# A change to a kernel

A Trainium2 kernel in raw Bass. Each change is traced through the code before it is run; then its result is given, and at the end why.

## The inputs

From the reference program:

~~~python
kernel_name = 'mk_adj_ffn_d4_adj_r2_d029d0'
~~~

The reference program's inputs, by name, type and shape:

~~~text
x: float32 [32, 256, 128]
adj: float32 [256, 256]
L0_gnn_W1: float32 [128, 128]
L0_gnn_b1: float32 [128]
L0_gnn_W2: float32 [128, 128]
L0_gnn_b2: float32 [128]
L0_ffn_gate_w: float32 [128, 8]
L0_ffn_gate_b: float32 [8]
L0_ffn_W1: float32 [8, 128, 256]
L0_ffn_b1: float32 [8, 256]
L0_ffn_W2: float32 [8, 256, 128]
L0_ffn_b2: float32 [8, 128]
L1_gnn_W1: float32 [256, 128]
L1_gnn_b1: float32 [256]
L1_gnn_g1: float32 [256]
L1_gnn_be1: float32 [256]
L1_gnn_W2: float32 [128, 256]
L1_gnn_b2: float32 [128]
L1_gnn_g2: float32 [128]
L1_gnn_be2: float32 [128]
L1_ffn_W_gat: float32 [128, 16]
L1_ffn_att_src: float32 [4, 4]
L1_ffn_att_dst: float32 [4, 4]
L1_ffn_b_gat: float32 [16]
L1_ffn_ln_gamma: float32 [16]
L1_ffn_ln_beta: float32 [16]
L1_ffn_W1: float32 [4, 128, 256]
L1_ffn_b1: float32 [4, 256]
L1_ffn_W2: float32 [4, 256, 128]
L1_ffn_b2: float32 [4, 128]
L1_ffn_edge_index: int32 [2, 524288]
L2_gnn_Wg0: float32 [128, 128]
L2_gnn_bg0: float32 [128]
L2_gnn_Wg1: float32 [128, 128]
L2_gnn_bg1: float32 [128]
L2_gnn_Wih: float32 [4, 512, 128]
L2_gnn_Whh: float32 [4, 512, 128]
L2_gnn_bih: float32 [4, 512]
L2_gnn_bhh: float32 [4, 512]
L2_ffn_router_w1: float32 [128, 64]
L2_ffn_router_b1: float32 [64]
L2_ffn_router_w2: float32 [64, 6]
L2_ffn_router_b2: float32 [6]
L2_ffn_expert_w1: float32 [6, 128, 128]
L2_ffn_expert_b1: float32 [6, 128]
L2_ffn_expert_w2: float32 [6, 128, 128]
L2_ffn_expert_b2: float32 [6, 128]
L2_ffn_expert_w3: float32 [6, 128, 128]
L2_ffn_expert_b3: float32 [6, 128]
L3_gnn_W_lin: float32 [128, 128]
L3_gnn_W_val: float32 [128, 128]
L3_gnn_a: float32 [4, 32]
L3_gnn_W_out: float32 [128, 128]
L3_gnn_src: int32 [256]
L3_gnn_dst: int32 [256]
L3_ffn_Wg: float32 [128, 8]
L3_ffn_bg: float32 [8]
L3_ffn_bias: float32 [8]
L3_ffn_W1: float32 [8, 128, 256]
L3_ffn_b1: float32 [8, 256]
L3_ffn_W2: float32 [8, 256, 128]
L3_ffn_b2: float32 [8, 128]
~~~

## The kernel

This version passes the check below. Parts that the changes do not touch are left out, as marked.

~~~python
from contextlib import ExitStack
import numpy as np
import concourse.bass as bass
from concourse import mybir
P = 128
B, N, D = 32, 256, 128
HALF = N // P
TOK = B * N
T = TOK // P
GRP = 4
NG = T // GRP
COLS = GRP * P
# ... lines 13 to 19 left out
AX = mybir.AxisListType
class Chain:
    def __init__(self, eng, sem, start=0):
        self.eng, self.sem, self.start, self.n = eng, sem, start, 0
    def __call__(self, ins, lag=0):
        self.free(ins)
        self.eng.wait_ge(self.sem, self.start + self.n - lag)
    def free(self, ins):
        self.n += 1
        ins.then_inc(self.sem, 1)
# ... lines 30 to 36 left out
    def sb(self, name, shape, dt=F32):
        return self.ctx.enter_context(self.nc.sbuf_tensor(f"{self.tag}_{name}", shape, dt))
# ... lines 39 to 42 left out
    def sems(self, *names):
        return [self.sem(n) for n in names]
# ... lines 45 to 50 left out
    g.ones = s.sb("ones", [P, P])
# ... lines 52 to 55 left out
    g.fidx = s.sb("fidx", [P, N])
# ... lines 57 to 82 left out
            def _(sp):
                src = x_in.rearrange("b (h p) d -> p (b h) d", p=P)
                sp.dma_start(g.x[:, 0:T // 2, :], src[:, 0:T // 2, :]).then_inc(loaded, 16)
                sp.dma_start(g.x[:, T // 2:T, :], src[:, T // 2:T, :]).then_inc(loaded, 16)
                sp.wait_ge(loaded, 32)
# ... lines 88 to 92 left out
            def _(sp):
                dst = out.rearrange("b (h p) d -> p (b h) d", p=P)
                sp.dma_start(dst[:, 0:T // 2, :], g.x[:, 0:T // 2, :]).then_inc(stored, 16)
                sp.dma_start(dst[:, T // 2:T, :], g.x[:, T // 2:T, :]).then_inc(stored, 16)
                sp.wait_ge(stored, 32)
# ... lines 98 to 106 left out
        ring = s.sb("ring", [P, 2, GRP, P]) if xn is None else None
        tp = s.ps("tp", [P, 2, COLS])
        stats_done, aggr_done, std_done, dve_step, norm_ready, dve_xn, act_xn, transposed, copied, loaded = s.sems(
            "stats_done", "aggr_done", "std_done", "dve_step", "norm_ready", "dve_xn", "act_xn", "transposed", "copied", "loaded")
# ... lines 111 to 115 left out
                def _(sp):
                    for dst, src in loads:
                        sp.dma_start(dst, src, allow_slow_non_contiguous=True).then_inc(loaded, 16)
                    sp.wait_ge(loaded, 16 * len(loads))
# ... lines 120 to 168 left out
    for sel, m, src in ((sel1, m1, l), (sel2, m2, tmp)):
# ... lines 170 to 187 left out
        rr = s.sb("rr", [P, T])
# ... lines 189 to 306 left out
        py = s.ps("py", [P, 2, GRP, P])
# ... lines 308 to 358 left out
    E, _, H = W1.shape
# ... lines 360 to 375 left out
            def _(sp):
                for dst, src in pairs:
                    sp.dma_start(dst, src, allow_slow_non_contiguous=True).then_inc(loaded, 16)
                sp.wait_ge(loaded, 16 * len(pairs))
# ... lines 380 to 385 left out
        py = s.ps("py", [P, 2, GRP, P])
# ... lines 387 to 450 left out
            def _(pe):
                for n, (dst, src) in enumerate(jobs):
                    if n >= 2:
                        pe.wait_ge(copied, n - 1)
                    q, p = dst.shape
                    nc.tensor.transpose(tp[0:q, n % 2, 0:p], src, g.ident[0:p, 0:p]).then_inc(turned, 1)
            @block.scalar
            def _(act):
                for n, (dst, src) in enumerate(jobs):
                    act.wait_ge(turned, n + 1)
                    q, p = dst.shape
                    nc.scalar.activation(dst, tp[0:q, n % 2, 0:p], ACT.Copy).then_inc(copied, 1)
# ... lines 463 to 478 left out
            def _(act):
                with act.Fori(0, NG // 4) as quad:
                    for j in range(4):
                        i = quad * 4 + j
                        act.wait_ge(summed, i + 1)
                        nc.scalar.activation(outT[:, bass.ds(quad * (4 * COLS) + j * COLS, COLS)], acc[:, j, :],
                                             func).then_inc(moved, 1)
def linear_T(nc, g, tag, ins, W, outs, func, bias):
    K, M = len(ins), len(outs)
    with Scope(nc, tag) as s:
# ... lines 489 to 491 left out
        with nc.Block() as block:
# ... lines 493 to 505 left out
            def _(act):
                with act.Fori(0, NG // per) as turn:
                    for j in range(per):
                        cols = bass.ds(turn * (per * COLS) + j * COLS, COLS)
                        for m in range(M):
                            act.wait_ge(done, turn * 4 + j * M + m + 1)
                            nc.scalar.activation(outs[m][:, cols], acc[:, j * M + m, :], func,
                                                 bias=bias[:, m:m + 1]).then_inc(moved, 1)
def to_tokens(nc, g, tag, inT, W, bias, dst, add=False):
# ... lines 515 to 561 left out
            def _(dve):
                for i in range(B // GRP):
                    dve.wait_ge(done, i + 1)
                    for nh in range(HALF):
                        dst = xv[:, bass.ts(i, GRP), nh, :]
                        last = nc.vector.tensor_tensor(dst, dst, acc[:, i % 2, nh, :, :], ALU.add)
                    last.then_inc(added, 1)
# ... lines 569 to 576 left out
        stats_done, aggr_done, std_done, dve_step, affine_ready, applied = s.sems(
            "stats_done", "aggr_done", "std_done", "dve_step", "affine_ready", "applied")
# ... lines 579 to 624 left out
        dve_step, deg_done, root_done, diag_done, row_done = s.sems("dve_step", "deg_done", "root_done", "diag_done", "row_done")
# ... lines 626 to 647 left out
            def _(act):
                act.wait_ge(deg_done, 1)
                nc.scalar.activation(dinv[:, :], dinv[:, :], ACT.Sqrt).then_inc(root_done, 1)
            @block.tensor
            def _(pe):
                pe.wait_ge(diag_done, HALF)
                for h in range(HALF):
                    last = nc.tensor.matmul(drow[:, bass.ts(h, P)], g.ones[:, :], tmp[:, h, 0:P], start=True, stop=True)
                last.then_inc(row_done, 1)
def lstm_skips(nc, g, tag, hT, WihT, WhhT, bias):
    MAXW = B * (N // 2)
    with Scope(nc, tag) as s:
# ... lines 660 to 665 left out
        gates_mm, gates_act, cell_done, tanh_done, state_done, dve_step = s.sems(
# ... lines 667 to 669 left out
        for p in range(1, 5):
            bb = {1: 2, 2: 4, 3: 4, 4: 8}[p]
# ... lines 672 to 675 left out
        for n, (p, st, b0, bb) in enumerate(work):
            start_of[(p, st, b0)] = n
        def view(buf, n):
            p, st, b0, bb = work[n]
            nw = N // p
            return buf[:, b0 * nw:(b0 + bb) * nw]
        def nodes(n, st):
            p, _, b0, bb = work[n]
# ... lines 684 to 687 left out
        def last_writer(n):
            p, st, b0, bb = work[n]
# ... lines 690 to 694 left out
        with nc.Block() as block:
# ... lines 696 to 712 left out
            def _(act):
                def tanh_cell(n):
                    act.wait_ge(cell_done, n + 1)
                    src = view(cst, n) if work[n][0] > 1 else wide(fc[:, n % 2, :], n)
                    nc.scalar.activation(wide(tc_[:, n % 2, :], n), src, ACT.Tanh).then_inc(tanh_done, 1)
                for n, (p, st, b0, bb) in enumerate(work):
# ... lines 719 to 721 left out
                    for k, f in enumerate((ACT.Sigmoid, ACT.Sigmoid, ACT.Tanh, ACT.Sigmoid)):
                        last = nc.scalar.activation(wide(gt[:, n % 2, k, :], n), wide(acc[:, n % 2, k, :], n), f,
                                                    bias=bias[:, p - 1, k:k + 1])
# ... lines 725 to 729 left out
            def _(dve):
                link = Chain(dve, dve_step)
                def cell(n):
                    p, st, b0, bb = work[n]
# ... lines 734 to 742 left out
                def state(n):
                    p, st, b0, bb = work[n]
# ... lines 745 to 759 left out
def sum_bias(nc, tag, a, b):
    with Scope(nc, tag) as s:
        summed = s.sem("summed")
        with nc.Block() as block:
            @block.vector
            def _(dve):
                nc.vector.tensor_tensor(a, a, b, ALU.add).then_inc(summed, 1)
def lstm_weights(nc, g, tag, Wih, Whh, bih, bhh, WihT, WhhT, bias):
    NP, G4, _ = Wih.shape
# ... lines 769 to 781 left out
HEADS, EXP = 4, 4
HE = HEADS * EXP
ROWS = HE + HEADS
SUB = 8
SHIFT_ROOM = 70.0
def leaky(nc, link, out, z, slope=0.2):
    link(nc.vector.scalar_tensor_tensor(out, z, slope, z, ALU.mult, ALU.max))
def gat_scores(nc, g, tag, xnT, W_gat, att_src, att_dst, b_gat, ln_g, ln_b, edges, scores):
    EDG = edges.shape[1]
    C = EDG // P
    LAST = TOK - 1
    TURN = 2 * SUB
# ... lines 794 to 797 left out
    with Scope(nc, tag) as s:
        rows = s.sb("rows", [P, T, ROWS])
# ... lines 800 to 806 left out
        with Scope(nc, tag + "n") as n:
# ... lines 808 to 815 left out
            (loaded, h_done, dve_step, top_done, topall_done, rows_done, stored, last_loaded, exp_in,
             exp_out) = n.sems("loaded", "h_done", "dve_step", "top_done", "topall_done", "rows_done", "stored",
                               "last_loaded", "exp_in", "exp_out")
            with nc.Block() as block:
                @block.sync
                def _(sp):
# ... lines 822 to 824 left out
                    sp.dma_start(table_s.rearrange("(t p) c -> p t c", p=P), rows[:, :, :]).then_inc(stored, 16)
# ... lines 826 to 829 left out
                def _(pe):
                    for t in range(T):
                        last = nc.tensor.matmul(ph[:, t, :], xnT[:, bass.ts(t, P)], W_gat, start=True, stop=True)
                    last.then_inc(h_done, 1)
                @block.gpsimd
                def _(pool):
                    pool.wait_ge(top_done, 1)
                    nc.gpsimd.partition_all_reduce(topall[:, :], top[:, :], P, bass.bass_isa.ReduceOp.max).then_inc(topall_done, 1)
# ... lines 838 to 869 left out
                def _(act):
                    for k, w in enumerate((wself, wlast)):
                        act.wait_ge(exp_in, k + 1)
                        nc.scalar.activation(w[:, :, :], w[:, :, :], ACT.Exp).then_inc(exp_out, 1)
        with Scope(nc, tag + "e") as e:
            src = e.sb("src", [P, C + TURN], I32)
# ... lines 876 to 881 left out
            with Scope(nc, tag + "k") as k:
# ... lines 883 to 885 left out
                loaded, dve_step, cnt_done, cntall_done = k.sems("loaded", "dve_step", "cnt_done", "cntall_done")
                with nc.Block() as block:
                    @block.sync
                    def _(sp):
                        sp.dma_start(src[:, 0:C], edges[0, :].rearrange("(p c) -> p c", p=P)).then_inc(loaded, 16)
                        sp.dma_start(dst[:, 0:C], edges[1, :].rearrange("(p c) -> p c", p=P)).then_inc(loaded, 16)
# ... lines 892 to 917 left out
                    def _(pool):
                        pool.wait_ge(cnt_done, 1)
                        nc.gpsimd.partition_all_reduce(cntall[:, :], cnt[:, :], P, bass.bass_isa.ReduceOp.max).then_inc(cntall_done, 1)
            with Scope(nc, tag + "p") as k:
# ... lines 922 to 927 left out
                (marks, dve_step, rep_done, zero_done, hot_ready, hot_used, hist_done) = k.sems(
                    "marks", "dve_step", "rep_done", "zero_done", "hot_ready", "hot_used", "hist_done")
                with nc.Block() as block:
                    @block.gpsimd
                    def _(pool):
                        nc.gpsimd.iota(rep[:, :, :], [[1, P], [0, TURN]], base=0, channel_multiplier=0,
                                       allow_small_or_imprecise_dtypes=True).then_inc(rep_done, 1)
                        nc.gpsimd.memset(zeros[:, :], 0.0).then_inc(zero_done, 1)
                    @block.vector
                    def _(dve):
                        kf = key[:, :].bitcast(F32)
                        pf = packed[:, :].bitcast(F32)
                        STEPS = 6
# ... lines 941 to 950 left out
                        with dve.Fori(0, C // (2 * TURN)) as i:
                            for j in range(2):
# ... lines 953 to 956 left out
                                nc.vector.tensor_tensor(ohh[:, j, :, :], rep[:, 0:T, :],
                                                        dhigh[:, cols].unsqueeze(1).to_broadcast([P, T, TURN]),
                                                        ALU.is_equal).then_inc(hot_ready, 1)
# ... lines 960 to 974 left out
            with Scope(nc, tag + "s") as k:
# ... lines 976 to 986 left out
                (marks, dve_step, split_done, idx_ready, exp_in, exp_out, hot_ready, hot_used,
                 sums_done, loop_step) = k.sems("marks", "dve_step", "split_done", "idx_ready", "exp_in", "exp_out",
                                                "hot_ready", "hot_used", "sums_done", "loop_step")
                gathered = k.sems("gathered0", "gathered1")
                load = lambda eng: eng.value_load(turns_i[0:1, 0:1], min_val=1, max_val=C // TURN)
                with nc.Block() as block:
                    @block.vector
                    def _(dve):
# ... lines 995 to 1008 left out
                        STEPS = 2 * (4 + 2 * SUB)
# ... lines 1010 to 1058 left out
                    def _(act):
                        turns = load(act)
                        with act.Fori(0, turns) as i:
                            for j in range(2):
                                act.wait_ge(exp_in, i * 2 + j + 1)
                                nc.scalar.activation(ex[:, j, :, :], ex[:, j, :, :], ACT.Exp).then_inc(exp_out, 1)
# ... lines 1065 to 1083 left out
        with Scope(nc, tag + "f") as f:
            num = f.sb("num", [P, T, HEADS, EXP])
            den = f.sb("den", [P, T, HEADS])
# ... lines 1087 to 1090 left out
            loaded, dve_step, root_in, root_out = f.sems("loaded", "dve_step", "root_in", "root_out")
            with nc.Block() as block:
                @block.sync
                def _(sp):
                    for k, src_v in enumerate((b_gat, ln_g, ln_b)):
                        sp.dma_start(vec[:, k, :], src_v.partition_broadcast(P)).then_inc(loaded, 16)
                @block.scalar
                def _(act):
                    act.wait_ge(root_in, 1)
                    nc.scalar.activation(v[:, :], v[:, :], ACT.Sqrt, bias=g.eps5[:, :], scale=1.0 / HE).then_inc(root_out, 1)
                @block.vector
                def _(dve):
                    link = Chain(dve, dve_step)
                    flat = lambda x: x[:, :, :, :].rearrange("p t h e -> p t (h e)")
# ... lines 1105 to 1128 left out
                    dve.sem_inc(root_in, 1)
                    dve.wait_ge(root_out, 1)
# ... lines 1131 to 1137 left out
def edge_attention(nc, g, tag, W_lin, W_val, a, W_out, src, dst):
# ... lines 1139 to 1141 left out
    with Scope(nc, tag) as s:
# ... lines 1143 to 1155 left out
        with Scope(nc, tag + "i") as k:
            pa = k.ps("pa", [P, EC, N])
            tmp = k.sb("tmp", [P, EC, N])
            loaded, zeroed, dve_step, hot_done, gathered, log_in, log_out, amat_loaded = k.sems(
                "loaded", "zeroed", "dve_step", "hot_done", "gathered", "log_in", "log_out", "amat_loaded")
            with nc.Block() as block:
# ... lines 1162 to 1194 left out
                def _(pe):
                    pe.wait_ge(hot_done, 1)
                    for c in range(EC):
                        for h in range(HALF):
                            last = nc.tensor.matmul(pa[:, c, :], hot_n[:, 0, h, bass.ts(c, P)], g.adj[:, h, :],
                                                    start=(h == 0), stop=(h == HALF - 1))
                    last.then_inc(gathered, 1)
                @block.scalar
                def _(act):
                    act.wait_ge(log_in, 1)
                    nc.scalar.activation(lg[:, :], lg[:, :], ACT.Ln, bias=eps8[:, :]).then_inc(log_out, 1)
# ... lines 1206 to 1217 left out
        with Scope(nc, tag + "m") as k:
# ... lines 1219 to 1229 left out
            (dve_step, leaky_done, dots_done, sc_done, turned, exp_in, exp_out, ex_turned, ex_copied, sum_done,
             loop_step) = k.sems("dve_step", "leaky_done", "dots_done", "sc_done", "turned", "exp_in", "exp_out",
                                 "ex_turned", "ex_copied", "sum_done", "loop_step")
            JT = 16
            with nc.Block() as block:
                @block.vector
                def _(dve):
# ... lines 1237 to 1248 left out
                    STEPS = JT + 1
# ... lines 1250 to 1270 left out
                def _(act):
                    act.wait_ge(exp_in, 1)
                    nc.scalar.activation(ex[:, :], ex[:, :], ACT.Exp).then_inc(exp_out, 1)
# ... lines 1274 to 1296 left out
LEVELS = 5
POINTS = 39
PASSES = 3
EPS = 2.0 ** -24
LARGE = 2.0 ** 50
def laplacian(nc, g, tag, Bm):
    with Scope(nc, tag) as s:
# ... lines 1304 to 1307 left out
        half = s.sb("half", [P, HALF])
        drow = s.ps("drow", [P, N])
        dve_step, deg_done, root_done, diag_done, row_done = s.sems("dve_step", "deg_done", "root_done", "diag_done", "row_done")
        with nc.Block() as block:
# ... lines 1312 to 1341 left out
            def _(act):
                act.wait_ge(deg_done, 1)
                nc.scalar.activation(dinv[:, :], dinv[:, :], ACT.Sqrt).then_inc(root_done, 1)
            @block.tensor
            def _(pe):
                pe.wait_ge(diag_done, HALF)
                for h in range(HALF):
                    last = nc.tensor.matmul(drow[:, bass.ts(h, P)], g.ones[:, :], tmp[:, h, 0:P], start=True, stop=True)
                last.then_inc(row_done, 1)
def tridiagonalise(nc, g, tag, Bm, As, VV):
    STRIP = 32
    with Scope(nc, tag) as s:
# ... lines 1354 to 1360 left out
        sq = s.sb("sq", [P, N])
# ... lines 1362 to 1375 left out
        (masks, zeroed, init, marks, dstep, x_ready, squared, root_done, v_ready, av_done, row_done) = s.sems(
            "masks", "zeroed", "init", "marks", "dstep", "x_ready", "squared", "root_done", "v_ready", "av_done", "row_done")
        columns = ((below, ALU.is_gt, 0), (sub, ALU.is_equal, -1), (eye, ALU.is_equal, 0))
        rows = ((stair, ALU.is_gt, 1 - N), (hot, ALU.is_equal, -N))
# ... lines 1380 to 1382 left out
        with nc.Block() as block:
# ... lines 1384 to 1417 left out
            def _(act):
                for first, end, hs, c0 in phases:
                    times = unroll(first, end)
                    with act.Fori(first // times, end // times) as turn:
                        for u in range(times):
# ... lines 1423 to 1429 left out
                            nc.scalar.activation(w["root"], w["n2"], ACT.Sqrt).then_inc(root_done, 1)
            @block.vector
            def _(dve):
# ... lines 1433 to 1456 left out
                for first, end, hs, c0 in phases:
                    STEPS = 21 + 3 * len(hs)
                    W = N - c0
                    h0 = hs[0]
                    base = count
                    times = unroll(first, end)
                    with dve.Fori(first // times, end // times) as turn:
                        for u in range(times):
# ... lines 1465 to 1467 left out
                            at, nxt = bass.ds(i, 1), bass.ds(i + 1, 1)
# ... lines 1469 to 1507 left out
def apply_reflections(nc, g, tag, VV, X):
    SQUARINGS = 7
    with Scope(nc, tag) as s:
        VT = s.sb("VT", [P, HALF, N])
        L = s.sb("L", [P, HALF, P])
# ... lines 1513 to 1515 left out
        G = s.sb("G", [P, HALF, P])
# ... lines 1517 to 1524 left out
        mm_done, dve_step, low_done, ready = s.sems("mm_done", "dve_step", "low_done", "ready")
        with nc.Block() as block:
            @block.gpsimd
            def _(pool):
                nc.gpsimd.affine_select(out=low[:, :], in_=g.ones[:, :], compare_op=ALU.is_gt, fill=0.0, base=0,
                                        pattern=[[-1, P]], channel_multiplier=1).then_inc(low_done, 1)
# ... lines 1531 to 1610 left out
def tridiagonal_rows(nc, g, tag, As, dL, eL):
    with Scope(nc, tag) as s:
# ... lines 1613 to 1615 left out
        masks, zeroed, picked, rows_done, dve_step = s.sems("masks", "zeroed", "picked", "rows_done", "dve_step")
        with nc.Block() as block:
            @block.gpsimd
            def _(pool):
                for k in range(2):
                    nc.gpsimd.affine_select(out=pick[:, k, :, :], in_=As[:, :, :], compare_op=ALU.is_equal, fill=0.0,
                                            base=-k, pattern=[[P, HALF], [-1, N]], channel_multiplier=1).then_inc(picked, 1)
            @block.tensor
            def _(pe):
                pe.wait_ge(picked, 2)
                for k in range(2):
                    for h in range(HALF):
                        last = nc.tensor.matmul(row[:, k, :], g.ones[:, :], pick[:, k, h, :], start=(h == 0), stop=(h == 1))
                last.then_inc(rows_done, 1)
# ... lines 1630 to 1646 left out
def eigenvalues(nc, g, tag, dL, eL, lam):
    F = HALF * POINTS
    INNER = 17
    with Scope(nc, tag) as s:
# ... lines 1651 to 1654 left out
        ne2 = s.sb("ne2", [P, N])
# ... lines 1656 to 1660 left out
        part = s.sb("part", [P, F])
# ... lines 1662 to 1671 left out
        dve_step, kk_done, sums_done, total_done = s.sems("dve_step", "kk_done", "sums_done", "total_done")
        with nc.Block() as block:
            @block.gpsimd
            def _(pool):
                nc.gpsimd.iota(kk[:, :], [[0, HALF], [1, POINTS]], base=1, channel_multiplier=0,
                               allow_small_or_imprecise_dtypes=True).then_inc(kk_done, 1)
                nc.gpsimd.iota(kk0[:, :], [[1, F]], base=1, channel_multiplier=F,
                               allow_small_or_imprecise_dtypes=True).then_inc(kk_done, 1)
            @block.tensor
            def _(pe):
                pe.wait_ge(sums_done, 1)
                nc.tensor.matmul(total[:, :], g.ones[:, :], sums[:, :], start=True, stop=True).then_inc(total_done, 1)
            @block.vector
            def _(dve):
# ... lines 1686 to 1700 left out
                STEPS = 4 * INNER - 2 + 11
                TURNS = (N - 1) // INNER
                for turn in range(PASSES):
# ... lines 1704 to 1713 left out
                    base = link.n
                    with dve.Fori(0, TURNS) as j:
# ... lines 1716 to 1733 left out
                        inner.free(tt(cnt[:, :], cnt[:, :], part[:, :], ALU.add))
                        inner(nc.vector.tensor_copy(pos[:, 0, :], pos[:, INNER, :]))
                        assert inner.n == STEPS, inner.n
                    link.n = base + STEPS * TURNS
                    if turn == 0:
                        for k in range(0, N, J):
                            wide = [P, J, F]
                            link(tt(below[:, :, :], cnt[:, :].unsqueeze(1).to_broadcast(wide),
                                    g.fidx[:, k:k + J].unsqueeze(2).to_broadcast(wide), ALU.is_le))
                            link(nc.vector.tensor_reduce(sums[:, k:k + J], below[:, :, :], AX.X, ALU.add))
                        dve.sem_inc(sums_done, 1)
                        dve.wait_ge(total_done, 1)
                        for c in range(HALF):
                            part_c = diag[:, bass.ts(c, P)]
                            link(tt(part_c, total[:, bass.ts(c, P)], g.ident[:, :], ALU.mult))
                            link(nc.vector.tensor_reduce(up[:, c:c + 1], part_c, AX.X, ALU.add))
                    else:
                        by_c = cnt[:, :].rearrange("p (c k) -> p c k", c=HALF)
                        link(tt(by_c, by_c, g.pidx[:, :].unsqueeze(2).to_broadcast(per_c), ALU.is_le))
                        link(nc.vector.tensor_reduce(up[:, :], by_c, AX.X, ALU.add))
                    link(stt(lo[:, :], up[:, :], h[:, :], lo[:, :], ALU.mult, ALU.add))
                link(stt(lam[:, :], h[:, :].to_broadcast([P, HALF]), 0.5, lo[:, :], ALU.mult, ALU.add))
def eigenvectors(nc, g, tag, dL, eL, lam, V):
    L5 = LEVELS
# ... lines 1758 to 1771 stand in the diff
        m = s.sb("m", [P, HALF])
        co = s.sb("co", [P, L5, HALF, N])
        za = s.sb("za", [P, L5, HALF, N])
# ... lines 1775 to 1780 stand in the diff
        top = s.sb("top", [P, 1])
        limit = s.sb("limit", [P, 1])
        big = s.sb("big", [P, HALF])
        sg = s.sb("sg", [P, HALF])
        here = s.sb("here", [P, HALF])
# ... lines 1786 to 1916 stand in the diff
                link(tt(gam[:, :, :], gam[:, :, :], hot[:, :, :], ALU.subtract))
                link(stt(gam[:, :, :], gam[:, :, :], -1.0, gam[:, :, :], ALU.mult, ALU.max))
                link(nc.vector.tensor_reduce(m[:, :], gam[:, :, :], AX.X, ALU.min))
                wide = [P, HALF, N]
                link(ts(rev[:, :], g.fidx[:, :], -1.0, float(N), ALU.mult, ALU.add))
                link(tt(hot[:, :, :], gam[:, :, :], m[:, :].unsqueeze(2).to_broadcast(wide), ALU.is_equal))
# ... lines 1923 to 1944 stand in the diff
                z = za
                link(ts(z[:, :, :, :], z[:, :, :, :], 1e15, -1e15, ALU.min, ALU.max))
                link(tt(zb[:, :, :, :], z[:, :, :, :], z[:, :, :, :], ALU.mult))
                nc.vector.tensor_reduce(rn[:, :, :], zb[:, :, :, :], AX.X, ALU.add).then_inc(norm_in, 1)
                dve.wait_ge(norm_out, 1)
                link(nc.vector.reciprocal(rn[:, :, :], rn[:, :, :]))
                link(ts(sg[:, :], z[:, 0, :, 0], 0.0, 2.0, ALU.is_ge, ALU.mult))
                link(ts(sg[:, :], sg[:, :], -1.0, parity[:, :], ALU.add, ALU.mult))
                dve.wait_ge(top_out, 1)
                link(ts(limit[:, :], psum_top[:, :], 1.0, 8 * EPS / 2 ** 0.5, ALU.add, ALU.mult))
                for L in range(L5 - 2, -1, -1):
                    size = N >> L
                    tears = 1 << L
                    left, right = slice(size // 2 - 1, N, size), slice(size // 2, N, size)
                    e = eL[:, L, left]
                    many = [P, HALF, tears]
                    a, b = w1[:, :, 0:tears], w2[:, :, 0:tears]
                    link(stt(ae[:, 0:tears], e, -1.0, e, ALU.mult, ALU.max))
                    link(tt(a, z[:, L + 1, :, left], z[:, L + 1, :, right], ALU.add))
                    link(tt(a, a, ae[:, 0:tears].unsqueeze(1).to_broadcast(many), ALU.mult))
                    link(nc.vector.tensor_reduce(big[:, :], a, AX.X, ALU.add))
                    link(stt(big[:, :], big[:, :], -1.0, big[:, :], ALU.mult, ALU.max))
                    link(tt(big[:, :], big[:, :], rn[:, L + 1, :], ALU.mult))
# ... lines 1968 to 1981 left out
def back_and_refine(nc, g, tag, Bm, VV, V, U, UT):
    with Scope(nc, tag) as s:
        X = s.sb("X", [P, HALF, N])
# ... lines 1985 to 1999 left out
        mm_done, copied, dve_step = s.sems("mm_done", "copied", "dve_step")
# ... lines 2001 to 2065 left out
def laplacian_vectors(nc, g, tag, U, UT):
    with Scope(nc, tag) as s:
# ... lines 2068 to 2070 left out
        dL = s.sb("dL", [P, LEVELS, N])
        eL = s.sb("eL", [P, LEVELS, N])
        lam = s.sb("lam", [P, HALF])
# ... lines 2074 to 2235 left out
~~~

## The check

Each version is built for the chip and then run in the instruction-level simulator with its race detector on. The run must end, and the outputs must be finite and agree with the reference within bounds. A version can fail by a data race, a semaphore race, a deadlock, NaN or inf, wrong values, a read of memory that it has not written, or a refusal by the build. The simulator fills memory that was never written with NaN and refuses most reads of bytes that still belong to an earlier tile.

## Change 1, to the kernel above

~~~diff
--- before.py
+++ after.py
@@ -1758,14 +1758,13 @@
     BLK = N >> (LEVELS - 1)
     PAIRS = BLK - 1
     SWEEPS = N // BLK
-    ALL = [P, N + 1, 2, L5, HALF]
+    ALL = [P, N, 2, L5, HALF]
     with Scope(nc, tag) as s:
         q = s.sb("q", ALL)
-        ne2 = s.sb("ne2", [P, N + 1, 2, L5])
-        INNER = BLK
-        ring = s.sb("ring", [P, INNER + 1, 2, L5, HALF])
-        win = s.sb("win", [P, INNER, 2, L5])
-        rq = s.sb("rq", [P, 2, L5, HALF])
+        rq = s.sb("rq", ALL)
+        ne2 = s.sb("ne2", [P, N, 2, L5])
+        step = s.sb("step", [P, 2, L5, HALF])
+        nl = s.sb("nl", [P, HALF])
         gam = s.sb("gam", [P, HALF, N])
         hot = s.sb("hot", [P, HALF, N])
         rev = s.sb("rev", [P, N])
@@ -1775,6 +1774,7 @@
         zb = s.sb("zb", [P, L5, HALF, N])
         rn = s.sb("rn", [P, L5, HALF])
         ae = s.sb("ae", [P, N])
+        sqe = s.sb("sqe", [P, 2, N])
         se = s.sb("se", [P, N])
         w1 = s.sb("w1", [P, HALF, 8])
         w2 = s.sb("w2", [P, HALF, 8])
@@ -1786,131 +1786,178 @@
         psum_top = s.ps("psum_top", [P, 1])
         parity = s.sb("parity", [P, 1])
         dq = s.sb("dq", [P, BLK])
-        eq = s.sb("eq", [P, PAIRS])
+        eq = s.sb("eq", [P, PAIRS, 2])
         keep = s.sb("keep", [P, PAIRS])
         last = s.sb("last", [P, PAIRS])
         picks = s.sb("picks", [P, 3, PAIRS])
         pk = s.sb("pk", [P, 3])
-        names = ["l", "rte", "sig0", "root", "sign", "den", "sig", "gam0", "gam1", "p", "c", "s0", "s1", "r", "ri", "t", "u", "ci", "ci2", "hit"]
+        wide_w = s.sb("wide_w", [P, BLK])
+        G = s.sb("G", [P, BLK])
+        rr = s.sb("rr", [P, BLK, 2])
+        ri = s.sb("ri", [P, PAIRS, 2])
+        sn = s.sb("sn", [P, PAIRS])
+        dn = s.sb("dn", [P, PAIRS])
+        names = ["l", "rte", "root", "half", "sig0", "sq0", "rti", "sign", "den", "nsig", "p", "num", "z", "rp", "hit"]
         row = s.sb("row", [P, len(names)])
         v = {n: row[:, k:k + 1] for k, n in enumerate(names)}
-        dve_step, top_in, top_out, root_in, root_out, norm_in, norm_out = s.sems(
-            "dve_step", "top_in", "top_out", "root_in", "root_out", "norm_in", "norm_out")
-        with nc.Block() as block:
+        (dve_step, pivot_step, squares, ne2_set, nl_set, filled, top_in, top_out, rte_in, rte_out, root_in, root_out, norm_in,
+         norm_out) = s.sems("dve_step", "pivot_step", "squares", "ne2_set", "nl_set", "filled", "top_in", "top_out", "rte_in",
+                            "rte_out", "root_in", "root_out", "norm_in", "norm_out")
+        with nc.Block() as block:
+            @block.gpsimd
+            def _(pool):
+                for L in range(L5):
+                    if L >= 2:
+                        pool.wait_ge(ne2_set, 2 * (L - 1))
+                    a = sqe[:, L % 2, :]
+                    nc.gpsimd.tensor_tensor(a, eL[:, L, :], eL[:, L, :], ALU.mult).then_inc(squares, 1)
+                    pool.wait_ge(squares, 2 * L + 1)
+                    nc.gpsimd.tensor_scalar(a, a, -1.0, -1e-30, ALU.mult, ALU.min).then_inc(squares, 1)
+                    pool.wait_ge(squares, 2 * L + 2)
+                    nc.gpsimd.tensor_scalar(ne2[:, 1:N, 0, L], sqe[:, L % 2, 0:N - 1], LARGE * LARGE, None, ALU.mult).then_inc(ne2_set, 1)
+                    nc.gpsimd.tensor_scalar(ne2[:, 0:N, 1, L], sqe[:, L % 2, ::-1], LARGE * LARGE, None, ALU.mult).then_inc(ne2_set, 1)
             @block.tensor
             def _(pe):
                 pe.wait_ge(top_in, 1)
                 nc.tensor.matmul(psum_top[:, :], g.ones[:, :], top[:, :], start=True, stop=True).then_inc(top_out, 1)
             @block.scalar
             def _(act):
-                with act.Fori(0, SWEEPS) as k:
-                    act.wait_ge(root_in, k * 2 + 1)
-                    nc.scalar.activation(v["rte"], v["rte"], ACT.Sqrt).then_inc(root_out, 1)
-                    act.wait_ge(root_in, k * 2 + 2)
-                    nc.scalar.activation(v["root"], v["root"], ACT.Sqrt).then_inc(root_out, 1)
+                def roots(k):
+                    act.wait_ge(rte_in, k + 1)
+                    nc.scalar.activation(v["rte"], v["rte"], ACT.Sqrt).then_inc(rte_out, 1)
+                    act.wait_ge(root_in, k + 1)
+                    nc.scalar.activation(v["root"], v["sq0"], ACT.Sqrt, bias=g.ones[:, 0:1]).then_inc(root_out, 1)
+                act.wait_ge(nl_set, 1)
+                for L in range(L5):
+                    for c in range(HALF):
+                        for a, d in enumerate((dL[:, L, :], dL[:, L, ::-1])):
+                            nc.scalar.activation(q[:, :, a, L, c], d, ACT.Identity, scale=LARGE, bias=nl[:, c:c + 1]).then_inc(filled, 1)
+                for k in range(SWEEPS):
+                    roots(k)
                 act.wait_ge(norm_in, 1)
                 nc.scalar.activation(rn[:, :, :], rn[:, :, :], ACT.Sqrt).then_inc(norm_out, 1)
             @block.vector
             def _(dve):
                 tt, ts, stt = nc.vector.tensor_tensor, nc.vector.tensor_scalar, nc.vector.scalar_tensor_tensor
                 link = Chain(dve, dve_step)
+                ts(nl[:, :], lam[:, :], -LARGE, None, ALU.mult).then_inc(nl_set, 1)
                 tt(top[:, :], lam[:, 1:2], g.ident[:, P - 1:P], ALU.mult).then_inc(top_in, 1)
-                link(nc.vector.memset(q[:, N, :, :, :], 1.0))
-                link(nc.vector.memset(ne2[:, N, :, :], -1.0))
-                link(nc.vector.memset(ne2[:, 0, 0, :], -1.0))
-                for L in range(L5):
-                    for c in range(HALF):
-                        link(ts(q[:, 0:N, 0, L, c], dL[:, L, :], lam[:, c:c + 1], LARGE, ALU.subtract, ALU.mult))
-                        link(ts(q[:, 0:N, 1, L, c], dL[:, L, ::-1], lam[:, c:c + 1], LARGE, ALU.subtract, ALU.mult))
-                    link(stt(ae[:, :], eL[:, L, :], -1.0, eL[:, L, :], ALU.mult, ALU.mult))
-                    link(ts(ae[:, :], ae[:, :], -1e-30, LARGE * LARGE, ALU.min, ALU.mult))
-                    link(nc.vector.tensor_copy(ne2[:, 1:N, 0, L], ae[:, 0:N - 1]))
-                    link(nc.vector.tensor_copy(ne2[:, 0:N, 1, L], ae[:, ::-1]))
-                link(stt(q[:, 0, :, :, :], q[:, 0, :, :, :], 0.0, q[:, 0, :, :, :], ALU.is_equal, ALU.add))
-                link(nc.vector.tensor_copy(ring[:, 0, :, :, :], q[:, 0, :, :, :]))
+                def pivots(r, part):
+                    if r == N - 1 and part > 0:
+                        return
+                    if r == 0 and part == 0:
+                        dve.wait_ge(filled, 2 * L5 * HALF)
+                        dve.wait_ge(ne2_set, 2 * L5)
+                        stt(q[:, 0, :, :, :], q[:, 0, :, :, :], 0.0, q[:, 0, :, :, :], ALU.is_equal, ALU.add).then_inc(pivot_step, 1)
+                    dve.wait_ge(pivot_step, 4 * r + part + 1)
+                    if part == 0:
+                        nc.vector.reciprocal(rq[:, r, :, :, :], q[:, r, :, :, :]).then_inc(pivot_step, 1)
+                    elif part == 1:
+                        tt(step[:, :, :, :], rq[:, r, :, :, :], ne2[:, r + 1, :, :].unsqueeze(3).to_broadcast([P, 2, L5, HALF]),
+                           ALU.mult).then_inc(pivot_step, 1)
+                    elif part == 2:
+                        tt(q[:, r + 1, :, :, :], q[:, r + 1, :, :, :], step[:, :, :, :], ALU.add).then_inc(pivot_step, 1)
+                    else:
+                        nxt = q[:, r + 1, :, :, :]
+                        stt(nxt, nxt, 0.0, nxt, ALU.is_equal, ALU.add).then_inc(pivot_step, 1)
                 e = eL[:, LEVELS - 1, 0:PAIRS]
-                link(ts(dq[:, :], dL[:, LEVELS - 1, 0:BLK], 1.0, None, ALU.add))
-                link(tt(eq[:, :], e, e, ALU.mult))
+                link(nc.vector.memset(eq[:, :, :], 0.0))
+                link.free(ts(dq[:, :], dL[:, LEVELS - 1, 0:BLK], 1.0, None, ALU.add))
+                link.free(tt(eq[:, :, 0], e, e, ALU.mult))
                 link(nc.vector.memset(parity[:, :], 1.0))
-                base = link.n
-                PRE, PER = 26, 17
-                STEPS = 2 + PRE + PER * PAIRS - 1 + 3 + 5
-                with dve.Fori(0, SWEEPS) as k:
-                    link = Chain(dve, dve_step, k * STEPS + base)
-                    rows = bass.ds(k * INNER + 1, INNER)
-                    link.free(ts(ring[:, 1:INNER + 1, :, :, :].rearrange("p n a l c -> p (n a l c)"),
-                                 q[:, rows, :, :, :].rearrange("p n a l c -> p (n a l c)"), 1.0, None, ALU.mult))
-                    link(ts(win[:, :, :, :].rearrange("p n a l -> p (n a l)"),
-                            ne2[:, rows, :, :].rearrange("p n a l -> p (n a l)"), 1.0, None, ALU.mult))
-                    link(tt(keep[:, :], dq[:, 0:PAIRS], dq[:, 1:BLK], ALU.mult))
-                    link(stt(keep[:, :], keep[:, :], -1.0, keep[:, :], ALU.mult, ALU.max))
-                    link(stt(keep[:, :], keep[:, :], EPS * EPS, eq[:, :], ALU.mult, ALU.is_lt))
-                    link(tt(eq[:, :], eq[:, :], keep[:, :], ALU.mult))
-                    link(tt(last[:, :], keep[:, :], g.fidx[:, 1:BLK], ALU.mult))
-                    link(nc.vector.tensor_reduce(v["l"], last[:, :], AX.X, ALU.max))
+                r = 0
+                for k in range(SWEEPS):
+                    def between(n):
+                        if k > 0:
+                            pivots(r + n // 4, n % 4)
+                    sq = eq[:, :, 0]
+                    link.free(tt(keep[:, :], dq[:, 0:PAIRS], dq[:, 1:BLK], ALU.mult))
+                    between(0)
+                    dve.wait_ge(dve_step, link.n)
+                    link.free(stt(keep[:, :], keep[:, :], -1.0, keep[:, :], ALU.mult, ALU.max))
+                    between(1)
+                    dve.wait_ge(dve_step, link.n)
+                    link.free(stt(keep[:, :], keep[:, :], EPS * EPS, sq, ALU.mult, ALU.is_lt))
+                    between(2)
+                    dve.wait_ge(dve_step, link.n)
+                    link.free(tt(last[:, :], keep[:, :], g.fidx[:, 1:BLK], ALU.mult))
+                    link.free(tt(sq, sq, keep[:, :], ALU.mult))
+                    dve.wait_ge(dve_step, link.n - 1)
+                    link.free(nc.vector.tensor_reduce(v["l"], last[:, :], AX.X, ALU.max))
+                    between(3)
+                    dve.wait_ge(dve_step, link.n)
                     link(ts(last[:, :], g.fidx[:, 1:BLK], v["l"], None, ALU.is_equal))
-                    for j, src in enumerate((eq[:, :], dq[:, 0:PAIRS], dq[:, 1:BLK])):
-                        link(tt(picks[:, j, :], src, last[:, :], ALU.mult))
-                    link(nc.vector.tensor_reduce(pk[:, :], picks[:, :, :], AX.X, ALU.add))
-                    ts(v["rte"], pk[:, 0:1], 1e-36, None, ALU.max).then_inc(root_in, 1)
-                    dve.wait_ge(root_out, k * 2 + 1)
-                    link(nc.vector.reciprocal(v["ri"], v["rte"]))
-                    link(ts(v["sig0"], pk[:, 1:2], pk[:, 2:3], 0.5, ALU.subtract, ALU.mult))
-                    link(tt(v["sig0"], v["sig0"], v["ri"], ALU.mult))
-                    link(tt(v["root"], v["sig0"], v["sig0"], ALU.mult))
-                    ts(v["root"], v["root"], 1.0, None, ALU.add).then_inc(root_in, 1)
+                    for j, src in enumerate((sq, dq[:, 0:PAIRS], dq[:, 1:BLK])):
+                        link.free(tt(picks[:, j, :], src, last[:, :], ALU.mult))
+                    dve.wait_ge(dve_step, link.n)
+                    link.free(nc.vector.tensor_reduce(pk[:, :], picks[:, :, :], AX.X, ALU.add))
+                    between(4)
+                    dve.wait_ge(dve_step, link.n)
+                    ts(v["rte"], pk[:, 0:1], 1e-36, None, ALU.max).then_inc(rte_in, 1)
+                    link.free(ts(v["half"], pk[:, 1:2], pk[:, 2:3], 0.5, ALU.subtract, ALU.mult))
+                    between(5)
+                    dve.wait_ge(rte_out, k + 1)
+                    link(nc.vector.reciprocal(v["rti"], v["rte"]))
+                    link.free(tt(v["sig0"], v["half"], v["rti"], ALU.mult))
+                    between(6)
+                    dve.wait_ge(dve_step, link.n)
+                    tt(v["sq0"], v["sig0"], v["sig0"], ALU.mult).then_inc(root_in, 1)
                     link(ts(v["sign"], v["sig0"], 0.0, 2.0, ALU.is_ge, ALU.mult))
-                    dve.wait_ge(root_out, k * 2 + 2)
-                    link(stt(v["den"], v["sign"], -1.0, v["root"], ALU.add, ALU.mult))
-                    link(tt(v["den"], v["den"], v["sig0"], ALU.add))
+                    link.free(ts(v["sign"], v["sign"], -1.0, None, ALU.add))
+                    between(7)
+                    dve.wait_ge(dve_step, link.n)
+                    dve.wait_ge(root_out, k + 1)
+                    link(stt(v["den"], v["root"], v["sign"], v["sig0"], ALU.mult, ALU.add))
                     link(nc.vector.reciprocal(v["den"], v["den"]))
-                    link(tt(v["den"], v["den"], v["rte"], ALU.mult))
-                    link(tt(v["sig"], pk[:, 2:3], v["den"], ALU.subtract))
-                    link(tt(v["gam0"], dq[:, 0:1], v["sig"], ALU.subtract))
-                    link(stt(v["hit"], v["gam0"], 0.0, keep[:, 0:1], ALU.is_gt, ALU.mult))
-                    link(ts(v["hit"], v["hit"], -2.0, 1.0, ALU.mult, ALU.add))
-                    link(tt(parity[:, :], parity[:, :], v["hit"], ALU.mult))
-                    link(tt(v["p"], v["gam0"], v["gam0"], ALU.mult))
+                    link(stt(v["nsig"], v["den"], v["rte"], pk[:, 2:3], ALU.mult, ALU.subtract))
+                    link(ts(wide_w[:, :], dq[:, :], v["nsig"], None, ALU.add))
+                    link.free(tt(v["p"], wide_w[:, 0:1], wide_w[:, 0:1], ALU.mult))
+                    link.free(tt(v["z"], eq[:, 0, 0:1], wide_w[:, 0:1], ALU.mult))
+                    link.free(nc.vector.tensor_copy(G[:, 0:1], wide_w[:, 0:1]))
+                    link.free(stt(v["hit"], wide_w[:, 0:1], 0.0, keep[:, 0:1], ALU.is_gt, ALU.mult))
+                    if k > 0:
+                        r += 2
                     for i in range(PAIRS):
-                        bb, g0, g1 = eq[:, i:i + 1], v[f"gam{i % 2}"], v[f"gam{(i + 1) % 2}"]
-                        sn, sn_old = v[f"s{i % 2}"], v[f"s{(i + 1) % 2}"]
-                        link.free(ts(v["r"], v["p"], bb, 1e-37, ALU.add, ALU.add))
-                        link(nc.vector.reciprocal(rq[:, :, :, :], ring[:, i, :, :, :]), lag=1)
-                        link.free(nc.vector.reciprocal(v["ri"], v["r"]))
-                        if i > 0:
-                            link.free(tt(eq[:, i - 1:i], sn_old, v["r"], ALU.mult))
-                        dve.wait_ge(link.sem, link.start + link.n - (2 if i > 0 else 1))
-                        link(tt(rq[:, :, :, :], rq[:, :, :, :],
-                                win[:, i, :, :].unsqueeze(3).to_broadcast([P, 2, L5, HALF]), ALU.mult), lag=2 if i > 0 else 1)
-                        link.free(stt(v["c"], v["p"], 1e-37, v["ri"], ALU.add, ALU.mult))
-                        link(tt(sn, bb, v["ri"], ALU.mult), lag=2)
-                        link(tt(ring[:, i + 1, :, :, :], ring[:, i + 1, :, :, :], rq[:, :, :, :], ALU.add), lag=2)
-                        link(ts(v["ci"], v["c"], 1e-30, None, ALU.max), lag=1)
-                        pivot = ring[:, i + 1, :, :, :]
-                        link(stt(pivot, pivot, 0.0, pivot, ALU.is_equal, ALU.add), lag=3)
-                        link.free(tt(v["t"], sn, g0, ALU.mult))
-                        link(ts(v["u"], dq[:, i + 1:i + 2], v["sig"], v["c"], ALU.subtract, ALU.mult), lag=3)
-                        link(nc.vector.reciprocal(v["ci2"], v["ci"]), lag=1)
-                        link.free(tt(g1, v["u"], v["t"], ALU.subtract))
-                        link(stt(dq[:, i:i + 1], dq[:, i + 1:i + 2], g0, v["t"], ALU.add, ALU.add), lag=1)
-                        link(stt(v["p"], g1, g1, v["ci2"], ALU.mult, ALU.mult), lag=1)
-                        link(tt(dq[:, i:i + 1], dq[:, i:i + 1], v["u"], ALU.subtract), lag=1)
-                    link(nc.vector.reciprocal(rq[:, :, :, :], ring[:, PAIRS, :, :, :]))
-                    link(tt(eq[:, PAIRS - 1:PAIRS], v[f"s{(PAIRS - 1) % 2}"], v["p"], ALU.mult))
-                    link(tt(rq[:, :, :, :], rq[:, :, :, :],
-                            win[:, PAIRS, :, :].unsqueeze(3).to_broadcast([P, 2, L5, HALF]), ALU.mult))
-                    link(tt(dq[:, PAIRS:BLK], v["sig"], v[f"gam{PAIRS % 2}"], ALU.add))
-                    link(tt(ring[:, INNER, :, :, :], ring[:, INNER, :, :, :], rq[:, :, :, :], ALU.add))
-                    pivot = ring[:, INNER, :, :, :]
-                    link(stt(pivot, pivot, 0.0, pivot, ALU.is_equal, ALU.add))
-                    link(ts(q[:, rows, :, :, :].rearrange("p n a l c -> p (n a l c)"),
-                            ring[:, 1:INNER + 1, :, :, :].rearrange("p n a l c -> p (n a l c)"), 1.0, None, ALU.mult))
-                    link(nc.vector.tensor_copy(ring[:, 0, :, :, :], ring[:, INNER, :, :, :]))
-                    assert link.n == STEPS, (link.n, STEPS)
-                link = Chain(dve, dve_step)
-                link.n = base + STEPS * SWEEPS
-                flat = q[:, 0:N, :, :, :].rearrange("p n a l c -> p (n a l c)")
-                link(ts(flat, flat, 1e37, -1e37, ALU.min, ALU.max))
+                        more = r < N and (k > 0 or i >= 6)
+                        dve.wait_ge(dve_step, link.n)
+                        link.free(ts(rr[:, i, :], eq[:, i, :], v["p"], 1e-37, ALU.add, ALU.add))
+                        if more:
+                            pivots(r, 0)
+                        dve.wait_ge(dve_step, link.n)
+                        link.free(nc.vector.reciprocal(ri[:, i, :], rr[:, i, :]))
+                        link.free(stt(v["num"], wide_w[:, i + 1:i + 2], rr[:, i, 1:2], v["z"], ALU.mult, ALU.subtract))
+                        if more:
+                            pivots(r, 1)
+                        if i == 0:
+                            link.free(ts(v["hit"], v["hit"], -2.0, 1.0, ALU.mult, ALU.add))
+                        dve.wait_ge(dve_step, link.n)
+                        link.free(tt(G[:, i + 1:i + 2], v["num"], ri[:, i, 0:1], ALU.mult))
+                        link.free(ts(v["rp"], ri[:, i, 1:2], rr[:, i, 0:1], 1e30, ALU.mult, ALU.min))
+                        if more:
+                            pivots(r, 2)
+                        if i == 0:
+                            link.free(tt(parity[:, :], parity[:, :], v["hit"], ALU.mult))
+                        dve.wait_ge(dve_step, link.n)
+                        p_out = v["p"] if i + 1 < PAIRS else rr[:, PAIRS, 0:1]
+                        link.free(stt(p_out, G[:, i + 1:i + 2], G[:, i + 1:i + 2], v["rp"], ALU.mult, ALU.mult))
+                        if i + 1 < PAIRS:
+                            link.free(tt(v["z"], eq[:, i + 1, 0:1], G[:, i + 1:i + 2], ALU.mult))
+                        if more:
+                            pivots(r, 3)
+                            r += 1
+                    link.free(tt(sn[:, :], sq, ri[:, :, 0], ALU.mult))
+                    link.free(tt(dn[:, :], dq[:, 1:BLK], G[:, 0:PAIRS], ALU.add))
+                    dve.wait_ge(dve_step, link.n)
+                    link.free(tt(sq, sn[:, :], rr[:, 1:BLK, 0], ALU.mult))
+                    link.free(tt(dq[:, 0:PAIRS], dn[:, :], G[:, 1:BLK], ALU.subtract))
+                    link(tt(dq[:, PAIRS:BLK], G[:, PAIRS:BLK], v["nsig"], ALU.subtract))
+                while r < N:
+                    for part in range(4):
+                        pivots(r, part)
+                    r += 1
+                dve.wait_ge(pivot_step, 4 * (N - 1) + 2)
+                ends = q[:, :, :, 0, :]
+                link(ts(ends, ends, 1e37, -1e37, ALU.min, ALU.max))
                 for c in range(HALF):
                     link(tt(gam[:, c, :], q[:, 0:N, 0, 0, c], q[:, N - 1::-1, 1, 0, c], ALU.add))
                     link(ts(hot[:, c, :], dL[:, 0, :], lam[:, c:c + 1], LARGE, ALU.subtract, ALU.mult))
@@ -1923,22 +1970,14 @@
                 link(tt(hot[:, :, :], hot[:, :, :], rev[:, :].unsqueeze(1).to_broadcast(wide), ALU.mult))
                 link(nc.vector.tensor_reduce(m[:, :], hot[:, :, :], AX.X, ALU.max))
                 link(tt(hot[:, :, :], rev[:, :].unsqueeze(1).to_broadcast(wide), m[:, :].unsqueeze(2).to_broadcast(wide), ALU.is_equal))
-                flat2 = ne2[:, 0:N, :, :].rearrange("p n a l -> p (n a l)")
-                half = N * L5
-                for part in range(4):
-                    piece = flat[:, bass.ts(part, half)]
-                    tiny = flat2[:, 0:half]
-                    link(ts(tiny, piece, 0.0, 1e-30, ALU.is_equal, ALU.mult))
-                    link(tt(piece, piece, tiny, ALU.add))
-                link(nc.vector.reciprocal(flat, flat))
                 link(nc.vector.memset(co[:, :, :, 0], 0.0))
                 for L in range(L5):
                     for c in range(HALF):
-                        link(stt(co[:, L, c, 1:N], eL[:, L, 0:N - 1], -LARGE, q[:, N - 2::-1, 1, L, c], ALU.mult, ALU.mult))
+                        link(stt(co[:, L, c, 1:N], eL[:, L, 0:N - 1], -LARGE, rq[:, N - 2::-1, 1, L, c], ALU.mult, ALU.mult))
                         link(nc.vector.tensor_tensor_scan(za[:, L, c, :], co[:, L, c, :], hot[:, c, :], 0.0, ALU.mult, ALU.add))
                 for L in range(L5):
                     for c in range(HALF):
-                        link(stt(co[:, L, c, :], eL[:, L, ::-1], -LARGE, q[:, N - 1::-1, 0, L, c], ALU.mult, ALU.mult))
+                        link(stt(co[:, L, c, :], eL[:, L, ::-1], -LARGE, rq[:, N - 1::-1, 0, L, c], ALU.mult, ALU.mult))
                         link(nc.vector.tensor_tensor_scan(zb[:, L, c, :], co[:, L, c, :], hot[:, c, ::-1], 0.0, ALU.mult, ALU.add))
                         link(tt(za[:, L, c, :], za[:, L, c, :], zb[:, L, c, ::-1], ALU.add))
                         link(tt(za[:, L, c, :], za[:, L, c, :], hot[:, c, :], ALU.subtract))
~~~

### Trace

**Step 1. Hunks in order.**
- Sizes: `ALL` loses its spare row. `rq` grows to `[P, N, 2, L5, HALF]`. `ne2` loses a row. `step` and `nl` are new; `ring` and `win` go.
- `sqe [P, 2, N]` is new.
- `eq` becomes `[P, PAIRS, 2]`. `wide_w`, `G`, `rr`, `ri`, `sn`, `dn` are new, the row names change, and there are 14 semaphores instead of 7.
- Pool builds `ne2`, ACT fills `q`, and the sweeps are unrolled. Pivots run on `pivot_step` between the QL instructions, which count on `dve_step`.
- The clamp covers level 0 only. The whole-`q` reciprocal goes, and `co` reads `rq`.

Constants: N = 256, L5 = 5, BLK = 16, PAIRS = 15, SWEEPS = 16.

**Step 2. Space.** `q` and `rq` take 20480 B each and `ne2` takes 10240 B. With `ring` (1360 B) and `win` gone, growth is about 21 KiB. The scope's large tiles (`q`, `rq`, `ne2`, `co`, `za`, `zb`, `gam`, `hot`) reach about 86 KB of the roughly 208 KiB that the Trainium skill's SBUF page gives as usable. `g.x` holds 32 KiB. Allocations of the outer scopes are partly left out, so a total cannot be formed.

**Step 3. Pool.** L = 0: the square brings `squares` to 1, wait 1, the min brings it to 2, wait 2, then two `ne2` writes bring `ne2_set` to 2. L = 2 rewrites `sqe[:, 0, :]` after `wait_ge("ne2_set", 2)`. Are both readers of level 0 finished? They are the first two increments, Pool's queue is FIFO, and an instruction completes only when all eight cores are done, so yes. L = 4 waits for 6, which covers level 2. Squares waits at L = 4 are 9 and 10, which match. All operands are in SBUF, so Pool may use them.

**Step 4. Unwritten `ne2`.** Pool writes `[1:N, 0]` and `[0:N, 1]`; row 0 of direction 0 stays unwritten. Part 1 reads `ne2[:, r + 1, :, :]` for r = 0..254, hence rows 1..255. The return at `r == N - 1 and part > 0` stops row 256. The removed memsets served rows nobody reads now.

**Step 5. ACT fill.** `nl` is written with `nl_set`, and ACT waits for 1. There are 5·2·2 = 20 fills, and DVE waits for `2 * L5 * HALF` = 20. The value is `LARGE*d - LARGE*lam`; LARGE is a power of two, so this equals the old `(d - lam) * LARGE` after one rounding. `Identity` takes a per-partition bias in SBUF, which the affine stage allows.

**Step 6. Pivot counts.** r = 0: the zero fix gives 1; wait 1, reciprocal gives 2; wait 2, `step` gives 3; wait 3, add gives 4; wait 4, fix gives 5. r = 1 part 0 waits for 5. A middle row r = 100 starts at 401. r = 255 part 0 waits for 1021 and gives 1022, and the final wait is 4·255 + 2 = 1022. `step` is rewritten at a wait of 4r + 2, past the earlier add at 4r.

**Step 7. Row schedule.** Does `between` run past row 255? Sweep 0 uses i = 6..14, so r = 9. Each later sweep takes 2 + 15 = 17. Sweep 15 starts at 9 + 14·17 = 247, `between` uses 247 and 248, and i = 0..6 takes 249..255. Then `more` is false at r = 256 and the while loop has nothing left. Every row of `rq` is written.

**Step 8. Same-engine hazards before the QL loop.** A DVE read after write needs a semaphore, by the Vector page. `keep` is waited for each time. `last` and `sq` are both issued freely, then `wait_ge(dve_step, link.n - 1)`: is `last` covered? It is the earlier of the two, so it is. `sq` is covered by the full wait after `between(3)`, before `picks`. `pk` is waited for before `rte` and `half`. `rti` follows `rte_out`; `sig0` is waited for before `sq0`. `sq0` bypasses the chain, but only ACT reads it, through `root_in`, and its next overwrite follows `root_out`. `sign` gets a full wait before `den`.

**Step 9. Inside the loop.** At i = 0 the top wait covers `p`, `z`, `G[0]`, `wide_w` and `hit`. `rr` is waited for before `ri` and `num`; those before `G[1]` and `rp`; those before `p` and `z`. `hit` is updated before one wait and read by `parity` after it. At i = 14, `p_out` is `rr[:, 15, 0:1]`. Is it written before `rr[:, 1:BLK, 0]` is read? The wait after `dn` covers it. `rr[:, 15, 1]` stays unwritten and unread. `dq` is rewritten only after `dn` completed, and the closing `link` waits for everything.

**Step 10. Algebra.** Old: c = (p + 1e-37)/r, g1 = c·(d − sig) − (b/r)·g0, p = g1²/c. New: `num` = w·rr1 − b·G, `G` = num·ri0, `rp` = rr0/rr1 limited at 1e30; these agree, since `nsig` = −sig. The `eq[:, i, 1]` column is zeroed by the memset, so rr1 = p + 1e-37. `sq` = b·ri0·rr0 of the next row, with plain p for the last, as before. `dq` = d + G[i] − G[i+1] equals the old d + g0 + t − u. `1/1e-37` is finite.

**Step 11. ACT handshake.** Sweep k waits for `rte_in` k + 1 and `root_in` k + 1; DVE raises each once per sweep and waits for `rte_out` and `root_out` k + 1. `root` is overwritten only after `root_in`, and the previous `den` was already waited for. ACT fills without needing DVE after `nl_set`, so no cycle forms. `norm_in` comes after 16 rounds.

**Step 12. Tail.** Only `q[..., 0, :]` is clamped; `gam` reads only level 0. In arithmetic alone, an infinite pivot would give `rq` = 0, at every level, where the old clamp gave 1e-37, both negligible in `co`. Can `rq` be infinite? The fix turns zero into 1 before part 0 of the row, row 0 included. The slices `N - 2::-1` and `N - 1::-1` have 255 and 256 elements, matching `co`. `rq` is read after the wait for 1022. Removed names `flat2`, `half` and `flat` are not read in printed later lines; the last lines are left out.

**Step 13. Weighing.** No fault was found. The riskiest new access is the read of `rr[:, 1:BLK, 0]` with `p_out` in row 15, closed by `dve.wait_ge(dve_step, link.n)` after `dn`. The remaining risk is the unseen space total and small rounding shifts in the parity count. The forecast is that the version passes.

Verdict before the run: it passes the check (chance of passing: 84 in 100).

### Result

The version passed the check. It also gave the right result on a Trainium2 chip.

## Why change 1 passed

A near version deadlocked:

~~~text
DeadlockException: Deadlock detected!
simulate(): machine quiescent with 6 timeline(s) still parked — deadlock:
  The program has branches, so an instruction said to be still to come may never run.
  Core 0: DVE is stuck at I-11328 (EventSemaphore, just before kernel.py:1942): l0g_vec_pivot_step (Sem132) is 1022 and must be >= 1023. Everything found on this core that adds to it has run; DVE I-11319 (Reciprocal, kernel.py:1852) is the last in program order.
[cut]
~~~

From that version to this one:

~~~diff
--- before.py
+++ after.py
@@ -1844,4 +1844,6 @@
                 tt(top[:, :], lam[:, 1:2], g.ident[:, P - 1:P], ALU.mult).then_inc(top_in, 1)
                 def pivots(r, part):
+                    if r == N - 1 and part > 0:
+                        return
                     if r == 0 and part == 0:
                         dve.wait_ge(filled, 2 * L5 * HALF)
@@ -1851,6 +1853,4 @@
                     if part == 0:
                         nc.vector.reciprocal(rq[:, r, :, :, :], q[:, r, :, :, :]).then_inc(pivot_step, 1)
-                    elif r == N - 1:
-                        return
                     elif part == 1:
                         tt(step[:, :, :, :], rq[:, r, :, :, :], ne2[:, r + 1, :, :].unsqueeze(3).to_broadcast([P, 2, L5, HALF]),
~~~

The place that could most easily have broken is row 255, where the pivot chain ends. `pivots` gives row r four increments, but the last row gives only one: after row 254, `pivot_step` is 4·255 + 1 = 1021, and the reciprocal of row 255 brings it to 1022. Sweep 15 still calls parts 1 to 3 for that row, at i = 6.

In the near version those calls reached `dve.wait_ge(pivot_step, 4 * r + part + 1)` before `elif r == N - 1: return`. Part 1 waits for 1022 and passes, then returns without an increment. Part 2 waits for 1023, which nothing supplies. The message says exactly this: `l0g_vec_pivot_step` "is 1022 and must be >= 1023", with the Reciprocal I-11319 as the last instruction that adds to it.

Here `if r == N - 1 and part > 0: return` stands before the wait, so no such wait is emitted. The final wait, 4·(N − 1) + 2 = 1022, is met. The deciding rule comes from the code and the message: a wait may ask for no more than the increments that exist.

The trace in hindsight. The forecast was right. Steps 6 and 7 decided it: the pivot count ends at 1022, the final wait asks for 1022, and row 255 falls in sweep 15 at i = 6. The cover was incomplete at one point: step 4 credits the early return only with stopping the read of row 256, and step 6 goes from part 0 of row 255 straight to the final wait. Neither notes that the return stands before the wait, which is what keeps parts 1 to 3 from asking for up to 1024. The result settles the doubt about the unseen space total and the doubt about rounding in the parity count, for the check's inputs.

To carry over. When a pipelined helper is cut short on its last trip, check that the early return stands before the wait as well as before the increment, and compare the largest value any emitted wait asks for with the number of increments.
